# A change to a kernel

A Trainium2 kernel in raw Bass. Each change is traced through the code before it is run; then its result is given, and at the end why.

## The inputs

The reference program's inputs, by name, type and shape:

~~~text
L0_attn_x: float32 [8, 1024, 256]
L0_attn_W_kv: float32 [256, 64]
L0_attn_g_kv: float32 [64]
L0_attn_W_kdec: float32 [64, 256]
L0_attn_W_vdec: float32 [64, 256]
L0_attn_W_q: float32 [256, 128]
L0_attn_W_qdec: float32 [128, 256]
L0_attn_W_krope: float32 [256, 512]
L0_attn_W_qrope: float32 [128, 512]
L0_attn_W_o: float32 [256, 256]
L0_ffn_W: float32 [256, 256]
L0_ffn_b: float32 [256]
L0_ffn_R: float32 [8, 256]
L0_ffn_A: float32 [8, 16, 256]
L0_ffn_B: float32 [8, 256, 16]
~~~

## The kernel

This version passes the check below. Parts that the changes do not touch are left out, as marked.

~~~python
from contextlib import ExitStack
import concourse.bass as bass
from concourse import mybir
F32 = mybir.dt.float32
F32R = mybir.dt.float32r
BF16 = mybir.dt.bfloat16
U32 = mybir.dt.uint32
ALU = mybir.AluOpType
ACT = mybir.ActivationFunctionType
AX_X = mybir.AxisListType.X
P = 128
B, T, D = 8, 1024, 256
H, DC, DR, DV = 16, 16, 32, 16
DQ = DC + DR
QR, KR = 128, 64
E, R = 8, 16
ER = E * R
KD = D // P
TB = T // P
HQ = 4
NQ = H // HQ
GT = 4
HALF = 512
WIDE = 256
PQ, PKR, PKC, PV_ = 0, HQ * DQ, HQ * DQ + HQ * DR, HQ * DQ + HQ * DR + HQ * DC
HLW = ER + E
STGW = 3 * P + 1
LN_EPS, RMS_EPS, GATE_EPS = 1e-5, 1e-6, 1e-6
NEG = -3.0e38
SCALE = float(DQ) ** -0.5
ATT = []
for h2 in range(T // HALF):
# ... lines 33 to 35 left out
NS = len(ATT)
UNITS = NS * HQ
DIAG = [s for s in range(NS) if ATT[s][4]]
HALF_END = [max(s for s in range(NS) if ATT[s][0] == h2) for h2 in range(2)]
MXC = []
# ... lines 41 to 46 left out
NM = len(MXC)
ODD = 64
SHIFT = ODD + DQ
HT = TB // 2
JOB_A, JOB_C = "before attention", "after attention"
USES = {JOB_A: 12, JOB_C: 9}
RT = 9
def mx_steps(i):
    return [m for m in range(NM) if MXC[m][1] == i]
LENGTH = 64
PROBS = 3
DVE_COST = {"low_half": 0.65, "mx_fold": 0.2, "o_read": 0.65, "o_rcp": 0.3, "o_mul": 0.4, "o_turn": 0.7, "stats": 0.7,
            "aggr": 0.5, "norm": 0.7, "wo": 0.7, "route": 0.25, "gated": 0.4, "y": 0.7, "ss": 0.2}
O_PARTS = ("o_read", "o_rcp", "o_mul", "o_turn")
def plan(att, proj, job, tail, load_cur):
    at = []
    def put(when, *step):
        at.append((when, len(at), step))
    cost = [ATT[n // HQ][3] + 60 for n in range(UNITS)]
    start = [LENGTH * sum(cost[:n]) / sum(cost) for n in range(UNITS + 1)]
    if tail:
        put(start[1], "pv_tail")
        for n, part in enumerate(O_PARTS):
            put(start[1] + (1.2 * n if att else 0) + 0.1, part, 1)
    if job:
        put(0 if att else start[1] + 0.3, "x_load")
    if att:
        for n in range(UNITS):
            put(start[n], "score", n // HQ, n % HQ)
        for s in range(NS - 1):
            put(start[HQ * (s + 1)] + 2.0, "pv", s)
        for n, part in enumerate(O_PARTS):
            put(start[HQ * (HALF_END[0] + 1)] + 2.1 + 1.2 * n, part, 0)
    if job:
        c = job == JOB_C
        if c:
            put(9.5, "wo", 0)
            put(11.5, "wo", 1)
        u = 13.5 if c else 6.5
        for k in range(1 if c else 2):
            put(u + 34 * k - 1, "stats", k, 0)
            put(u + 34 * k, "stats", k, 1)
            put(u + 34 * k + 1, "aggr", k)
            put(u + 34 * k + 3.5, "norm", k, 0)
            put(u + 34 * k + 4.5, "norm", k, 1)
        for k in range(2):
            put(u + 6.5 + 2 * k, "tr", k)
            put(u + 10.5 + 2 * k, "low", k)
            put(u + 30 + 2 * k, "y", k)
        for k in range(RT):
            put(u + 14 + 1.2 * k, "route", k)
        put(u + 25, "gated")
        put(u + 28, "gated_tr")
        put(u + 33.5, "x_store")
        if not c:
            put(u + 40, "tr2", 0)
            put(u + 42.5, "tr2", 1)
            put(u + 45, "qc")
            put(u + 47.5, "kv")
            put(u + 50, "ss")
            put(u + 52.5, "nx_store")
    if proj:
        items = [("low_half", 0, 0), ("low_half", 0, 1)]
        for i in range(TB):
# ... lines 111 to 115 left out
            items += [("low_half", i + 1, 1)] if i + 1 < TB else []
            items += [("mx", m) for m in ms[half:]]
            items += [("mx_fold", i // HT)] if i % HT == HT - 1 else []
        own = [DVE_COST[n] if n != "mx" else 0.25 + MXC[m][4] / 960 for n, m, *_ in items]
        others = sorted((w, DVE_COST[x[0]]) for w, _, x in at if x[0] in DVE_COST)
        now, end = 5.0, 62.0
        scale = (end - now - sum(d for _, d in others)) / sum(own)
        for (n, k, *e), d in zip(items, own):
            while others and others[0][0] <= now:
                now += others.pop(0)[1]
            put(now, n, k, *e)
            if n == "low_half" and e[0] == 0:
                put(max(now - 5.5, 0), "proj", k)
                put(max(now - 1.3, 0), "turn", k)
            elif n == "low_half":
                if k % HT == HT - 1:
                    put(now + 0.1, "k2", k // HT)
# ... lines 133 to 137 left out
                put(now + 1.6, "shift", k)
            now += d * scale
    if load_cur:
        put(60, "load_cur")
    return [step for _, _, step in sorted(at)]
TP_USES = [(n, a[0]) for n, *a in plan(True, True, None, True, False) if n in ("turn", "mx_turn")]
def tp_use(t, name, k):
    return len(TP_USES) * (t.g + 1) + TP_USES.index((name, k))
def zero(n):
    return isinstance(n, int) and n == 0
def first(t, g):
    return isinstance(t.g, int) and t.g == g
def first_turn(t):
    return first(t, 0)
def first_proj(t):
    return first(t, -1)
class Turn:
    def __init__(self, b, q, att=True, proj=True, load_cur=None, job=None, tail=True, J=0, w=0, JA=0, JC=0, prev=None):
        self.b, self.q, self.g = b, q, NQ * b + q
        self.att, self.proj, self.job, self.tail = att, proj, job, tail
        self.J, self.w, self.JA, self.JC, self.prev = J, w, JA, JC, prev
        self.load_cur = q == 2 if load_cur is None else load_cur
        self.steps = plan(att, proj, job, tail, self.load_cur)
def turns_before():
    none = dict(att=False, proj=False, tail=False)
    return [
        Turn(-1, 0, **none, job=JOB_A, J=0, w=0, JA=0),
        Turn(-1, 1, **none, job=JOB_A, J=1, w=12, JA=1, prev=JOB_A),
        Turn(-1, 2, **none),
        Turn(-1, 3, att=False, tail=False),
    ]
def turns_of(b, first=False, last=False):
    if first:
        J, w = 2, 24
    elif last:
        J, w = 4 * b - 2, 48 + 42 * (b - 1) - 24
    else:
        J, w = 4 * b, 48 + 42 * (b - 1)
    out = []
    for q in range(NQ):
        a = q < 2
        job = None if (a and last) or (not a and first) else (JOB_A if a else JOB_C)
        prev = JOB_A if (first or 0 < q < 3) else JOB_C
        if last and q == 2:
            prev = JOB_C
        out.append(Turn(b, q, proj=not (last and q == 3), load_cur=q == 2 and not last, job=job,
                        tail=not (first and q == 0), J=J + q, w=w + (12 * q if a else 24 + 9 * (q - 2)),
                        JA=2 * (b + 1) + q, JC=2 * (b - 1) + q - 2, prev=prev))
    return out
def turns_after():
    none = dict(att=False, proj=False)
    w = 48 + 42 * (B - 2) + 18
    return [
        Turn(B, 0, **none, tail=True, job=JOB_C, J=4 * B - 2, w=w, JC=2 * (B - 1), prev=JOB_C),
        Turn(B, 1, **none, tail=False, job=JOB_C, J=4 * B - 1, w=w + 9, JC=2 * B - 1, prev=JOB_C),
    ]
def build(nc, x, w1, bt, bias, wkvq, wkr, wkv, g_kv, wq, wo, cos, sin, out):
    with ExitStack() as ctx:
        def sb(name, shape, dt=F32):
            return ctx.enter_context(nc.sbuf_tensor(name, shape, dt))
        def bank(name, n=1):
            return ctx.enter_context(nc.psum_tensor(name, [P, n, HALF], F32))
        def sem(name):
            return ctx.enter_context(nc.semaphore(name))
        x1_d = nc.dram_tensor("x1_scratch", (2 * B, P, GT, D), F32).ap()
        nx_d = nc.dram_tensor("nx_scratch", (2, P, GT, STGW), F32).ap()
        kv_d = nc.dram_tensor("kv_scratch", (2, KR, GT, P), F32).ap()
        sh_d = nc.dram_tensor("shift_scratch", (2, HQ * HT, P), F32).ap()
        ao_d = nc.dram_tensor("ao_scratch", (B, D, T), F32).ap()
# ... lines 207 to 209 left out
        ones = sb("ones", [P, 2])
# ... lines 211 to 217 left out
        wkvq_s = sb("wkvq_s", [P, KD, KR + QR])
        wkr_s = sb("wkr_s", [P, KD, NQ, HQ * DR])
        wkv_s = sb("wkv_s", [KR, NQ, 2 * HQ * DC])
        wq_s = sb("wq_s", [P, NQ, HQ * DQ])
        wo_s = sb("wo_s", [P, KD, D])
        cos_s = sb("cos_s", [P, TB, DR])
        sin_s = sb("sin_s", [P, TB, DR])
        g_s = sb("g_s", [KR, 1])
        st = [sb(f"st{i}", [P, 2, HQ, T], F32R) for i in range(2)]
        k2_st = [sb(f"k2_st{i}", [P, HQ, T], F32R) for i in range(2)]
# ... lines 228 to 240 left out
        cur = sb("cur", [P, TB, STGW])
        kvc = sb("kvc", [KR, TB, P])
# ... lines 243 to 248 left out
        stg = sb("stg", [P, GT, STGW])
        kvs = sb("kvs", [KR, GT, P])
# ... lines 251 to 275 left out
        tp_b = bank("tp_b")
        wj_b = bank("wj_b")
        w_in = sem("w_in")
        const = sem("const")
        prep = sem("prep")
        x_in, ao_in = sem("x_in"), sem("ao_in")
        stored, nx_out, ao_out = sem("stored"), sem("nx_out"), sem("ao_out")
        cur_in = sem("cur_in")
        k2_in, shift_in, shift_out = sem("k2_in"), sem("shift_in"), sem("shift_out")
        st_full, exp_done, masked = sem("st_full"), sem("exp_done"), sem("masked")
        pv_done, o_read, o_rcp, o_nrm, o_ready = (sem("pv_done"), sem("o_read"), sem("o_rcp"), sem("o_nrm"),
# ... lines 287 to 298 left out
        exped = sem("exped")
        rcd, gates, gated = sem("rcd"), sem("gates"), sem("gated")
        ss_read, r_done = sem("ss_read"), sem("r_done")
        N_W = 11
        block = ctx.enter_context(nc.Block())
        def walk(eng, turn):
            for t in turns_before() + turns_of(0, first=True):
                turn(t)
            with eng.Fori(1, B - 1) as b:
                for t in turns_of(b):
                    turn(t)
            for t in turns_of(B - 1, last=True) + turns_after():
                turn(t)
        def stand_dve(c):
            nc.vector.tensor_copy(tick[:, c:c + 1], ones[:, 0:1])
        def stand_pool(c):
            nc.gpsimd.tensor_tensor(tick[:, c:c + 1], powers[:, 0:1], powers[:, 1:2], ALU.add)
        def f32(tensor):
            return tensor[tuple(slice(None) for _ in tensor.shape)].bitcast(F32)
        def heads(tensor, e, k):
            return tensor.rearrange("p s (y e) t -> p s y e t", e=2)[:, :, :, e, P * k:P * k + P]
        def job_use(t, name, k):
            order = ["tr0", "tr1", "low0", "low1", "gated_tr0", "y0", "y1"]
            if t.job == JOB_A:
                order += ["tr20", "tr21", "qc0", "kv0", "ss0"]
            else:
                order = ["wo0", "wo1"] + order
            return t.w + order.index(f"{name}{k}")
        @block.sync
        def _(sp):
            sp.dma_start(w1_s[:, :, :], w1.rearrange("(k p) n -> p k n", p=P)).then_inc(w_in, 16)
            sp.dma_start(bt_s[:, :], bt).then_inc(w_in, 16)
            sp.dma_start(hb_s[:, :], bias.rearrange("(a n) -> a n", a=1).to_broadcast([P, D])).then_inc(w_in, 16)
            sp.dma_start(wkvq_s[:, :, :], wkvq.rearrange("(k p) n -> p k n", p=P)).then_inc(w_in, 16)
            sp.dma_start(wkr_s[:, :, :, :], wkr.rearrange("(k p) q n -> p k q n", p=P)).then_inc(w_in, 16)
            sp.dma_start(wkv_s[:, :, :], wkv).then_inc(w_in, 16)
            sp.dma_start(g_s[:, :], g_kv).then_inc(w_in, 16)
            sp.dma_start(wq_s[:, :, :], wq).then_inc(w_in, 16)
            sp.dma_start(wo_s[:, :, :], wo.rearrange("(k p) n -> p k n", p=P)).then_inc(w_in, 16)
            sp.dma_start(cos_s[:, :, :], cos).then_inc(w_in, 16)
            sp.dma_start(sin_s[:, :, :], sin).then_inc(w_in, 16)
            def turn(t):
                g, b, q = t.g, t.b, t.q
                u = q % 2
                for name, *arg in t.steps:
                    if name == "x_load":
                        if t.prev is not None:
                            sp.wait_ge(stored, 16 * t.J)
                        if t.prev == JOB_A:
                            sp.wait_ge(normed[1], t.JA if t.job == JOB_A else 2 * b + 4)
                        if t.job == JOB_A:
                            sp.dma_start(xa[:, :, :], x_g[t.JA]).then_inc(x_in, 16)
                        else:
                            sp.dma_start(xa[:, :, :], x1_d[t.JC]).then_inc(x_in, 16)
                            sp.wait_ge(ao_out, 128 * NQ * b)
                            sp.wait_ge(wj_full, t.w)
# ... lines 355 to 358 left out
                    elif name == "x_store":
                        sp.wait_ge(wj_free, job_use(t, "y", 1) + 1)
                        if t.job == JOB_A:
                            sp.dma_start(x1_d[t.JA], xa[:, :, :]).then_inc(stored, 16)
                        else:
                            sp.dma_start(out_g[t.JC], xa[:, :, :]).then_inc(stored, 16)
                    elif name == "nx_store":
                        sp.wait_ge(r_done, t.JA + 1)
                        sp.wait_ge(wj_free, job_use(t, "kv", 0) + 1)
                        if not (isinstance(b, int) and b < 0):
                            sp.wait_ge(cur_in, 32 * (b + 1))
                        sp.dma_start(nx_d[q], stg[:, :, :]).then_inc(nx_out, 16)
                        sp.dma_start(kv_d[q], kvs[:, :, :]).then_inc(nx_out, 16)
                    elif name == "load_cur":
                        sp.wait_ge(nx_out, 64 * (b + 2))
                        if not (isinstance(b, int) and b < 0):
                            sp.wait_ge(wp_full, TB * NQ * (b + 1))
                            sp.wait_ge(wp_read, TB * NQ * (b + 1))
                        sp.dma_start(cur[:, :, :].rearrange("p (h t) n -> p h t n", h=2),
                                     nx_d.rearrange("h p t n -> p h t n")).then_inc(cur_in, 16)
                        sp.dma_start(kvc[:, :, :].rearrange("p (h t) n -> p h t n", h=2),
                                     kv_d.rearrange("h p t n -> p h t n")).then_inc(cur_in, 16)
                    elif name == "k2":
                        h2, v = arg[0], (q + 1) % 2
                        sp.wait_ge(tp_free, tp_use(t, "turn", HT * h2 + HT - 1) + 1)
                        k1, k2, cols = f32(st[v])[:, 1], f32(k2_st[v]), slice(HALF * h2, HALF * (h2 + 1))
                        sp.dma_start(k2[0:DQ, :, cols], k1[ODD:SHIFT, :, cols]).then_inc(k2_in, 16)
                        sp.dma_start(k2[ODD:SHIFT, :, cols], k1[0:DQ, :, cols]).then_inc(k2_in, 16)
                    elif name == "shift":
                        h2, v = arg[0], (q + 1) % 2
# ... lines 389 to 404 left out
            sp.wait_ge(stored, 16 * 4 * B)
            sp.wait_ge(nx_out, 64 * B)
            sp.wait_ge(ao_out, 128 * NQ * B)
        @block.tensor
        def _(pe):
            pe.wait_ge(w_in, 16 * N_W)
            pe.wait_ge(const, 10)
            pe.wait_ge(prep, 2)
            def turn(t):
                g, b, q = t.g, t.b, t.q
                u = q % 2
                for name, *arg in t.steps:
                    g, q = t.g, t.q
                    if name == "score":
# ... lines 419 to 421 left out
                        if j == 0 and a == 0:
                            pe.wait_ge(shift_in, 16 * (2 * g + h2 + 1))
                            pe.wait_ge(k2_in, 32 * (2 * g + h2 + 1))
                        if not (first_turn(t) and HQ * s + a < 2):
                            pe.wait_ge(exp_done, i - 1)
                        w = max(n, WIDE)
                        dst = st_b[:, a % 2, HALF - w:HALF]
# ... lines 429 to 431 left out
                        nc.tensor.matmul(dst, k2_st[u][0:SHIFT, a, P * j:P * j + P],
                                         q_st[u][0:SHIFT, a, q0:q0 + w], start=False, stop=True).then_inc(st_full, 1)
                    elif name in ("pv", "pv_tail"):
                        s, g, q = (arg[0], t.g, t.q) if name == "pv" else (NS - 1, t.g - 1, (t.q - 1) % NQ)
# ... lines 436 to 447 left out
                    elif name == "mx":
# ... lines 449 to 451 left out
                        if m == 0 or MXC[m - 1][1] != i:
                            pe.wait_ge(tp_free, tp_use(t, "turn", i) + 1)
                        if not (first_proj(t) and m < 2):
                            pe.wait_ge(mx_done, NM * (g + 1) + m - 1)
                        w = max(n, min(WIDE, k0 + n))
                        nc.tensor.matmul(mx_b[:, m % 2, HALF - w:HALF], q_st[v][0:SHIFT, a, P * i:P * i + P],
                                         k1_st[v][0:SHIFT, a, k0 + n - w:k0 + n], start=True, stop=True).then_inc(mx_full, 1)
                    elif name == "mx_turn":
                        h2 = arg[0]
                        pe.wait_ge(mx_folded, 2 * (g + 1) + h2 + 1)
                        pe.wait_ge(tp_free, tp_use(t, name, h2))
                        nc.tensor.transpose(tp_b[0:HQ * HT, 0, 0:P], mxf[:, HQ * HT * h2:HQ * HT * (h2 + 1)],
                                            ident[:, :]).then_inc(tp_full, 1)
                    elif name == "proj":
                        k = arg[0]
                        i = TB * (g + 1) + k
                        r = (q + 1) % NQ
                        if k == 0:
                            pe.wait_ge(cur_in, 32 * (b + 1 if q < 3 else b + 2))
                        if not (first_proj(t) and k == 0):
                            pe.wait_ge(wp_read, i)
                        nc.tensor.matmul(wp_b[:, 0, PQ:PKR], cur[:, k, 2 * P:3 * P], wq_s[:, r, :],
                                         start=True, stop=True)
# ... lines 475 to 477 left out
                        nc.tensor.matmul(wp_b[:, 0, PKC:PKC + 2 * HQ * DC], kvc[:, k, :], wkv_s[:, r, :],
                                         start=True, stop=True).then_inc(wp_full, 1)
                    elif name == "turn":
                        k = arg[0]
                        i = TB * (g + 1) + k
                        pe.wait_ge(roped, i + 1)
                        n = tp_use(t, name, k)
                        if not zero(n):
                            pe.wait_ge(tp_free, n)
                        flat = qk[:, k % 2, :, :].rearrange("p h c -> p (h c)")
                        for c in range(HALF // P):
                            last = nc.tensor.transpose(tp_b[:, 0, P * c:P * c + P], flat[:, P * c:P * c + P], ident[:, :])
                        last.then_inc(tp_full, 1)
                    elif name in ("wo", "tr", "low", "gated_tr", "y", "tr2", "qc", "kv", "ss"):
# ... lines 492 to 518 left out
                        elif name == "gated_tr":
                            pe.wait_ge(gated, t.J + 1)
                            for tk in range(GT):
                                last = nc.tensor.transpose(wj[:, P * tk:P * tk + P], gh[:, tk, :], ident[:, :])
# ... lines 523 to 527 left out
                                    nc.tensor.matmul(dst, xt[:, tk, kk, :], w1_s[:, kk, 0:D], start=(kk == 0), stop=False)
                                last = nc.tensor.matmul(dst, ght[:, P * tk:P * tk + P], bt_s[:, :], start=False, stop=True)
                        elif name == "qc":
                            for kk in range(KD):
                                last = nc.tensor.matmul(wj[:, :].rearrange("p (t c) -> p t c", c=P),
                                                        wkvq_s[:, kk, KR:KR + QR],
                                                        stg[:, :, kk * P:(kk + 1) * P], start=(kk == 0), stop=(kk == KD - 1))
# ... lines 535 to 545 left out
        @block.scalar
        def _(act):
            act.wait_ge(const, 10)
            def turn(t):
                g, b, q = t.g, t.b, t.q
                for name, *arg in t.steps:
                    if name == "score":
                        s, a = arg
                        n = ATT[s][3]
                        act.wait_ge(st_full, UNITS * g + HQ * s + a + 1)
                        if a == 0 and not (first_turn(t) and s < PROBS):
                            act.wait_ge(pv_done, NS * g + s - PROBS + 1)
                        nc.scalar.activation(probs[:, s % PROBS, a, 0:n], st_b[:, a % 2, HALF - n:HALF], ACT.Exp,
                                             scale=SCALE).then_inc(exp_done, 1)
                    elif name == "proj":
                        k = arg[0]
                        i = TB * (g + 1) + k
                        r = (q + 1) % NQ
                        act.wait_ge(wp_full, i + 1)
                        if not (first_proj(t) and k < 2):
                            act.wait_ge(tp_full, (tp_use(t, "turn", k - 2) if k > 1 else
                                                  tp_use(t, "turn", TB - 2 + k) - len(TP_USES)) + 1)
                        d = qk[:, k % 2, :, :]
# ... lines 569 to 575 left out
                        nc.scalar.activation(v_s[r][:, k, :, 0:DV],
                                             src[:, PV_:PV_ + HQ * DV].rearrange("p (a c) -> p a c", c=DV), ACT.Copy,
                                             scale=rms).then_inc(wp_read, 1)
                    elif name == "turn":
                        k = arg[0]
                        i = TB * (g + 1) + k
                        act.wait_ge(tp_full, tp_use(t, name, k) + 1)
                        for e in range(2):
                            rows = slice(ODD * e, ODD * e + DQ)
                            nc.scalar.activation(heads(st[(q + 1) % 2][rows], e, k),
                                                 tp_b[rows, 0, :].rearrange("p (s y n) -> p s y n", s=2, n=P),
                                                 ACT.Copy).then_inc(hi_done, 1)
                    elif name in ("tr", "low", "gated_tr", "tr2", "qc", "kv"):
                        k = arg[0] if arg else 0
                        act.wait_ge(wj_full, job_use(t, name, k) + 1)
                        wj = wj_b[:, 0, :]
                        if name == "tr":
# ... lines 593 to 598 left out
                        elif name == "tr2":
                            if k == 0 and not (isinstance(t.JA, int) and t.JA == 0):
                                act.wait_ge(nx_out, 32 * t.JA)
                            dst = stg[:, 2 * k:2 * k + 2, 0:2 * P]
                            src = wj.rearrange("p (t n) -> p t n", n=2 * P)
                        elif name == "qc":
                            dst, src = stg[:, :, 2 * P:3 * P], wj.rearrange("p (t n) -> p t n", n=P)
                        elif name == "kv":
                            nc.scalar.activation(kvs[:, :, :].rearrange("p t n -> p (t n)"), wj[0:KR, :], ACT.Copy)
                            dst, src = ksq[:, :], wj[0:KR, :]
                        nc.scalar.activation(dst, src, ACT.Square if name == "kv" else ACT.Copy).then_inc(wj_free, 1)
                    elif name == "route" and arg[0] == 3:
                        act.wait_ge(rt, RT * t.J + 3)
                        nc.scalar.activation(ex[:, :, :], ls[:, :, :], ACT.Exp).then_inc(exped, 1)
            walk(act, turn)
        @block.vector
        def _(dve):
            nc.vector.memset(o_b[:, :, :], 0.0).then_inc(const, 1)
            nc.vector.memset(mx_s[:, :, :], NEG).then_inc(const, 1)
            for i in range(2):
                nc.vector.memset(f32(st[i])[ODD - 32:ODD, :, :, :], 0.0)
                nc.vector.memset(f32(k2_st[i])[ODD - 32:ODD, :, :], 0.0)
                nc.vector.memset(f32(st[i])[P - 32:P, 1, :, :], 1.0)
            nc.vector.memset(qk[:, :, :, :], 0.0)
            nc.vector.memset(ones[:, :], 1.0).then_inc(const, 1)
            dve.wait_ge(w_in, 16 * N_W)
            nc.vector.tensor_scalar(hb_s[:, :], hb_s[:, :], 0.5, None, ALU.mult).then_inc(prep, 1)
            nc.vector.tensor_scalar(wkv_s[:, :, :], wkv_s[:, :, :], g_s[:, 0:1], None, ALU.mult).then_inc(prep, 1)
            dve.wait_ge(prep, 2)
            dve.wait_ge(const, 10)
            def turn(t):
                g, b, q = t.g, t.b, t.q
                for name, *arg in t.steps:
                    if name == "mx":
# ... lines 633 to 639 left out
                        if diag:
                            nc.vector.tensor_tensor_reduce(src, src, tri[:, HALF - n:HALF], 1.0, NEG, ALU.add,
                                                           ALU.max, dst).then_inc(mx_done, 1)
                        else:
                            nc.vector.tensor_reduce(dst, src, AX_X, ALU.max).then_inc(mx_done, 1)
                    elif name == "mx_fold":
                        h2 = arg[0]
                        n = 2 * (g + 1) + h2
                        dve.wait_ge(mx_done, NM * (g + 1) + max(mx_steps(HT * h2 + HT - 1)) + 1)
                        rows = slice(HQ * HT * h2, HQ * HT * (h2 + 1))
                        nc.vector.tensor_reduce(mxf[:, rows], mx_s[:, rows, :], AX_X, ALU.max).then_inc(mx_folded, 1)
# ... lines 651 to 728 left out
                    elif name == "route":
# ... lines 730 to 766 left out
                        elif k == 8:
                            dve.wait_ge(rt, n + 8)
                            nc.vector.scalar_tensor_tensor(out=den[:, :], in0=se[:, :], scalar=GATE_EPS, in1=sm[:, :],
                                                           op0=ALU.mult, op1=ALU.add).then_inc(rt, 1)
                    elif name == "gated":
                        dve.wait_ge(rt, RT * t.J + 9)
                        nc.vector.reciprocal(rc[:, :], den[:, :]).then_inc(rcd, 1)
                        dve.wait_ge(rcd, t.J + 1)
                        nc.vector.tensor_tensor(gate[:, :, :], em[:, :, :],
                                                rc[:, :].unsqueeze(2).to_broadcast([P, GT, E]), ALU.mult).then_inc(gates, 1)
                    elif name == "y":
                        k = arg[0]
# ... lines 779 to 781 left out
                        d = xa[:, 2 * k:2 * k + 2, :].rearrange("p t n -> p (t n)")
                        nc.vector.scalar_tensor_tensor(out=d, in0=wj_b[:, 0, :], scalar=0.5, in1=d, op0=ALU.mult,
                                                       op1=ALU.add).then_inc(wj_free, 1)
                    elif name == "ss":
                        dve.wait_ge(wj_full, job_use(t, name, 0) + 1)
                        nc.vector.tensor_scalar(ssv[:, :], wj_b[:, 0, 0:GT], 1.0 / KR, RMS_EPS, ALU.mult,
                                                ALU.add).then_inc(wj_free, 1)
            walk(dve, turn)
        @block.gpsimd
        def _(pool):
# ... lines 792 to 794 left out
            nc.gpsimd.iota(iota[:, :], pattern=[[1, E]], base=0, channel_multiplier=0,
                           allow_small_or_imprecise_dtypes=True).then_inc(const, 1)
            for i in range(NQ):
                last = nc.gpsimd.memset(v_s[i][:, :, :, :], 1.0)
            last.then_inc(const, 1)
            pool.wait_ge(const, 8)
            nc.gpsimd.affine_select(out=ident[:, :], in_=ident[:, :], compare_op=ALU.not_equal, fill=1.0, base=0,
                                    pattern=[[-1, P]], channel_multiplier=1).then_inc(const, 1)
            nc.gpsimd.affine_select(out=tri[:, HALF - P:HALF], in_=tri[:, HALF - P:HALF], compare_op=ALU.is_ge,
                                    fill=-1.0e38, base=0, pattern=[[-1, P]], channel_multiplier=1).then_inc(const, 1)
            pool.wait_ge(const, 10)
            pool.wait_ge(w_in, 16 * N_W)
            pool.wait_ge(prep, 2)
            def turn(t):
                g, b, q = t.g, t.b, t.q
                for name, *arg in t.steps:
                    if name == "score" and arg[1] == HQ - 1 and ATT[arg[0]][4]:
                        s = arg[0]
                        pool.wait_ge(exp_done, UNITS * g + HQ * (s + 1))
                        stand_pool(8 + DIAG.index(s))
                        d = probs[:, s % PROBS, :, 0:P]
                        nc.gpsimd.affine_select(out=d, in_=d, compare_op=ALU.is_ge, fill=0.0, base=0,
                                                pattern=[[0, HQ], [1, P]], channel_multiplier=-1).then_inc(masked, 1)
                    elif name == "proj":
                        k = arg[0]
                        i = TB * (g + 1) + k
                        pool.wait_ge(wp_read, i + 1)
                        d = qk[:, k % 2, :, :]
                        cs = cos_s[:, k, :].unsqueeze(1).to_broadcast([P, 2 * HQ, DR])
                        sn = sin_s[:, k, :].unsqueeze(1).to_broadcast([P, 2 * HQ, DR])
                        hd, rot_cos, rot_sin = DR // 2, rot_c[:, k % 2], rot_s[:, k % 2]
                        nc.gpsimd.tensor_tensor(rot_cos, d[:, :, DC:DQ], cs, ALU.mult)
                        nc.gpsimd.tensor_tensor(rot_sin[:, :, 0:hd], d[:, :, DC + hd:DQ], sn[:, :, 0:hd], ALU.mult)
                        nc.gpsimd.tensor_tensor(rot_sin[:, :, hd:DR], d[:, :, DC:DC + hd], sn[:, :, hd:DR],
                                                ALU.mult).then_inc(rot1, 1)
                        pool.wait_ge(rot1, i + 1)
                        nc.gpsimd.tensor_tensor(d[:, :, DC:DQ], rot_cos, rot_sin,
                                                ALU.add).then_inc(roped, 1)
                    elif name == "aggr":
                        k = arg[0]
                        n = t.JA if k else t.J
                        pool.wait_ge(stat2[k], n + 1)
                        stand_pool(6)
                        nc.gpsimd.tensor_scalar(ve[:, :], mv[:, :, 1], LN_EPS, None, ALU.add).then_inc(rv[k], 1)
                        pool.wait_ge(rv[k], n + 1)
                        nc.gpsimd.tensor_tensor(rs[:, :], ve[:, :], powers[:, :], ALU.pow).then_inc(rstd[k], 1)
                    elif name == "norm" and tuple(arg) == (0, 1):
                        pool.wait_ge(normed[0], t.J + 1)
                        nc.gpsimd.tensor_tensor(xa[:, :, :], xa[:, :, :],
                                                hb_s[:, :].unsqueeze(1).to_broadcast([P, GT, D]),
                                                ALU.add).then_inc(biased, 1)
                    elif name == "gated":
                        pool.wait_ge(gates, t.J + 1)
                        nc.gpsimd.tensor_tensor(gh.rearrange("p t (e r) -> p t e r", r=R),
                                                hl[:, :, 0:ER].rearrange("p t (e r) -> p t e r", r=R),
                                                gate[:, :, :].unsqueeze(3).to_broadcast([P, GT, E, R]),
                                                ALU.mult).then_inc(gated, 1)
                    elif name == "ss":
                        pool.wait_ge(wj_free, job_use(t, name, 0) + 1)
                        nc.gpsimd.tensor_tensor(stg[:, :, 3 * P], ssv[:, :], powers[:, :], ALU.pow).then_inc(r_done, 1)
            walk(pool, turn)
def kernel(L0_attn_x, L0_attn_W_kv, L0_attn_g_kv, L0_attn_W_kdec, L0_attn_W_vdec, L0_attn_W_q, L0_attn_W_qdec,
# ... lines 857 to 864 left out
    cos, sin = np.cos(emb), np.sin(emb)
# ... lines 866 to 885 left out
    args = [nc.dram_tensor(k, v.shape, F32, kind="ExternalInput").ap() for k, v in arrays.items()]
    out = nc.dram_tensor("out_y", (B * T, D), F32, kind="ExternalOutput").ap()
# ... lines 888 to 892 left out
~~~

## The check

Each version is built for the chip and then run in the instruction-level simulator with its race detector on. The run must end, and the outputs must be finite and agree with the reference within bounds. A version can fail by a data race, a semaphore race, a deadlock, NaN or inf, wrong values, a read of memory that it has not written, or a refusal by the build. The simulator fills memory that was never written with NaN and refuses most reads of bytes that still belong to an earlier tile.

## Change 1, to the kernel above

~~~diff
--- before.py
+++ after.py
@@ -58,53 +58,56 @@
 DVE_COST = {"low_half": 0.65, "mx_fold": 0.2, "o_read": 0.65, "o_rcp": 0.3, "o_mul": 0.4, "o_turn": 0.7, "stats": 0.7,
             "aggr": 0.5, "norm": 0.7, "wo": 0.7, "route": 0.25, "gated": 0.4, "y": 0.7, "ss": 0.2}
 O_PARTS = ("o_read", "o_rcp", "o_mul", "o_turn")
-def plan(att, proj, job, tail, load_cur):
+W = {'unit': 60, 'o_gap': 1.2, 'pv': 2.0, 'wo': 9.5, 'y_gap': 2.0, 'wo_lag': 2.0, 'job': 6.5, 'norm': 3.5, 'tr': 3.0, 'tr_gap': 2.0, 'y_end': 34.0, 'y_lag': 2.0, 'route': 14.0, 'route_gap': 1.2, 'gated': 2.0, 'q_gap': 2.5, 'mx': 0.25, 'mx_from': 5.0, 'mx_to': 62.0, 'proj': 6.5, 'turn': 1.3}
+def plan(att, proj, job, tail, load_cur, first_proj=False):
     at = []
     def put(when, *step):
         at.append((when, len(at), step))
-    cost = [ATT[n // HQ][3] + 60 for n in range(UNITS)]
+    cost = [ATT[n // HQ][3] + W['unit'] for n in range(UNITS)]
     start = [LENGTH * sum(cost[:n]) / sum(cost) for n in range(UNITS + 1)]
     if tail:
         put(start[1], "pv_tail")
         for n, part in enumerate(O_PARTS):
-            put(start[1] + (1.2 * n if att else 0) + 0.1, part, 1)
+            put(start[1] + (W['o_gap'] * n if att else 0) + 0.1, part, 1)
     if job:
         put(0 if att else start[1] + 0.3, "x_load")
     if att:
         for n in range(UNITS):
             put(start[n], "score", n // HQ, n % HQ)
         for s in range(NS - 1):
-            put(start[HQ * (s + 1)] + 2.0, "pv", s)
+            put(start[HQ * (s + 1)] + W['pv'], "pv", s)
         for n, part in enumerate(O_PARTS):
-            put(start[HQ * (HALF_END[0] + 1)] + 2.1 + 1.2 * n, part, 0)
+            put(start[HQ * (HALF_END[0] + 1)] + W['pv'] + 0.1 + W['o_gap'] * n, part, 0)
     if job:
         c = job == JOB_C
         if c:
-            put(9.5, "wo", 0)
-            put(11.5, "wo", 1)
-        u = 13.5 if c else 6.5
+            put(W['wo'], "wo", 0)
+            put(W['wo'] + W['y_gap'], "wo", 1)
+        u = W['wo'] + W['y_gap'] + W['wo_lag'] if c else W['job']
         for k in range(1 if c else 2):
-            put(u + 34 * k - 1, "stats", k, 0)
-            put(u + 34 * k, "stats", k, 1)
-            put(u + 34 * k + 1, "aggr", k)
-            put(u + 34 * k + 3.5, "norm", k, 0)
-            put(u + 34 * k + 4.5, "norm", k, 1)
+            v = u + (W['y_end'] if k else 0)
+            put(v - 1, "stats", k, 0)
+            put(v, "stats", k, 1)
+            put(v + 1, "aggr", k)
+            put(v + W['norm'], "norm", k, 0)
+            put(v + W['norm'] + 1, "norm", k, 1)
         for k in range(2):
-            put(u + 6.5 + 2 * k, "tr", k)
-            put(u + 10.5 + 2 * k, "low", k)
-            put(u + 30 + 2 * k, "y", k)
+            put(u + W['norm'] + W['tr'] + W['tr_gap'] * k, "tr", k)
+            put(u + W['norm'] + W['tr'] + W['tr_gap'] * (k + 2), "low", k)
+            put(u + W['y_end'] - W['y_lag'] + W['y_gap'] * (k - 1), "y", k)
         for k in range(RT):
-            put(u + 14 + 1.2 * k, "route", k)
-        put(u + 25, "gated")
-        put(u + 28, "gated_tr")
-        put(u + 33.5, "x_store")
+            put(u + W['route'] + W['route_gap'] * k, "route", k)
+        put(u + W['route'] + W['route_gap'] * RT, "gated")
+        put(u + W['y_end'] - W['y_lag'] - W['y_gap'] - W['gated'], "gated_tr")
+        put(u + W['y_end'] - 1.5, "x_store")
         if not c:
-            put(u + 40, "tr2", 0)
-            put(u + 42.5, "tr2", 1)
-            put(u + 45, "qc")
-            put(u + 47.5, "kv")
-            put(u + 50, "ss")
-            put(u + 52.5, "nx_store")
+            v = u + W['y_end'] + W['norm'] + W['tr']
+            put(v, "tr2", 0)
+            put(v + W['q_gap'], "tr2", 1)
+            put(v + W['q_gap'] * 2, "qc")
+            put(v + W['q_gap'] * 3, "kv")
+            put(v + W['q_gap'] * 4, "ss")
+            put(v + W['q_gap'] * 4 + 2, "nx_store")
     if proj:
         items = [("low_half", 0, 0), ("low_half", 0, 1)]
         for i in range(TB):
@@ -116,17 +119,19 @@
             items += [("low_half", i + 1, 1)] if i + 1 < TB else []
             items += [("mx", m) for m in ms[half:]]
             items += [("mx_fold", i // HT)] if i % HT == HT - 1 else []
-        own = [DVE_COST[n] if n != "mx" else 0.25 + MXC[m][4] / 960 for n, m, *_ in items]
+        own = [DVE_COST[n] if n != "mx" else W['mx'] + MXC[m][4] / 960 for n, m, *_ in items]
         others = sorted((w, DVE_COST[x[0]]) for w, _, x in at if x[0] in DVE_COST)
-        now, end = 5.0, 62.0
+        now, end = W['mx_from'], W['mx_to']
         scale = (end - now - sum(d for _, d in others)) / sum(own)
         for (n, k, *e), d in zip(items, own):
+            if first_proj and (n, k, *e) == ("low_half", HT, 0):
+                now = 2 * LENGTH
             while others and others[0][0] <= now:
                 now += others.pop(0)[1]
             put(now, n, k, *e)
             if n == "low_half" and e[0] == 0:
-                put(max(now - 5.5, 0), "proj", k)
-                put(max(now - 1.3, 0), "turn", k)
+                put(max(now - W['proj'], 0), "proj", k)
+                put(max(now - W['turn'], 0), "turn", k)
             elif n == "low_half":
                 if k % HT == HT - 1:
                     put(now + 0.1, "k2", k // HT)
@@ -138,7 +143,11 @@
                 put(now + 1.6, "shift", k)
             now += d * scale
     if load_cur:
-        put(60, "load_cur")
+        put(60, "load_cur", 0)
+        put(60, "load_cur", 1)
+    if first_proj:
+        put(0, "load_cur", 0)
+        put(1.5 * LENGTH, "load_cur", 1)
     return [step for _, _, step in sorted(at)]
 TP_USES = [(n, a[0]) for n, *a in plan(True, True, None, True, False) if n in ("turn", "mx_turn")]
 def tp_use(t, name, k):
@@ -152,19 +161,16 @@
 def first_proj(t):
     return first(t, -1)
 class Turn:
-    def __init__(self, b, q, att=True, proj=True, load_cur=None, job=None, tail=True, J=0, w=0, JA=0, JC=0, prev=None):
+    def __init__(self, b, q, att=True, proj=True, load_cur=False, job=None, tail=True, J=0, w=0, JA=0, JC=0, prev=None):
         self.b, self.q, self.g = b, q, NQ * b + q
         self.att, self.proj, self.job, self.tail = att, proj, job, tail
         self.J, self.w, self.JA, self.JC, self.prev = J, w, JA, JC, prev
-        self.load_cur = q == 2 if load_cur is None else load_cur
-        self.steps = plan(att, proj, job, tail, self.load_cur)
+        self.steps = plan(att, proj, job, tail, load_cur, self.g == -1 if isinstance(b, int) else False)
 def turns_before():
     none = dict(att=False, proj=False, tail=False)
     return [
         Turn(-1, 0, **none, job=JOB_A, J=0, w=0, JA=0),
-        Turn(-1, 1, **none, job=JOB_A, J=1, w=12, JA=1, prev=JOB_A),
-        Turn(-1, 2, **none),
-        Turn(-1, 3, att=False, tail=False),
+        Turn(-1, 3, att=False, tail=False, job=JOB_A, J=1, w=12, JA=1, prev=JOB_A),
     ]
 def turns_of(b, first=False, last=False):
     if first:
@@ -276,6 +282,9 @@
         tp_b = bank("tp_b")
         wj_b = bank("wj_b")
         w_in = sem("w_in")
+        w2_in = sem("w2_in")
+        blanked = sem("blanked")
+        folded = sem("folded")
         const = sem("const")
         prep = sem("prep")
         x_in, ao_in = sem("x_in"), sem("ao_in")
@@ -299,7 +308,7 @@
         exped = sem("exped")
         rcd, gates, gated = sem("rcd"), sem("gates"), sem("gated")
         ss_read, r_done = sem("ss_read"), sem("r_done")
-        N_W = 11
+        N_W, N_W2 = 3, 8
         block = ctx.enter_context(nc.Block())
         def walk(eng, turn):
             for t in turns_before() + turns_of(0, first=True):
@@ -329,14 +338,15 @@
             sp.dma_start(w1_s[:, :, :], w1.rearrange("(k p) n -> p k n", p=P)).then_inc(w_in, 16)
             sp.dma_start(bt_s[:, :], bt).then_inc(w_in, 16)
             sp.dma_start(hb_s[:, :], bias.rearrange("(a n) -> a n", a=1).to_broadcast([P, D])).then_inc(w_in, 16)
-            sp.dma_start(wkvq_s[:, :, :], wkvq.rearrange("(k p) n -> p k n", p=P)).then_inc(w_in, 16)
-            sp.dma_start(wkr_s[:, :, :, :], wkr.rearrange("(k p) q n -> p k q n", p=P)).then_inc(w_in, 16)
-            sp.dma_start(wkv_s[:, :, :], wkv).then_inc(w_in, 16)
-            sp.dma_start(g_s[:, :], g_kv).then_inc(w_in, 16)
-            sp.dma_start(wq_s[:, :, :], wq).then_inc(w_in, 16)
-            sp.dma_start(wo_s[:, :, :], wo.rearrange("(k p) n -> p k n", p=P)).then_inc(w_in, 16)
-            sp.dma_start(cos_s[:, :, :], cos).then_inc(w_in, 16)
-            sp.dma_start(sin_s[:, :, :], sin).then_inc(w_in, 16)
+            def load_attention():
+                sp.dma_start(wkvq_s[:, :, :], wkvq.rearrange("(k p) n -> p k n", p=P)).then_inc(w2_in, 16)
+                sp.dma_start(wkr_s[:, :, :, :], wkr.rearrange("(k p) q n -> p k q n", p=P)).then_inc(w2_in, 16)
+                sp.dma_start(wkv_s[:, :, :], wkv).then_inc(w2_in, 16)
+                sp.dma_start(g_s[:, :], g_kv).then_inc(w2_in, 16)
+                sp.dma_start(wq_s[:, :, :], wq).then_inc(w2_in, 16)
+                sp.dma_start(wo_s[:, :, :], wo.rearrange("(k p) n -> p k n", p=P)).then_inc(w2_in, 16)
+                sp.dma_start(cos_s[:, :, :], cos).then_inc(w2_in, 16)
+                sp.dma_start(sin_s[:, :, :], sin).then_inc(w2_in, 16)
             def turn(t):
                 g, b, q = t.g, t.b, t.q
                 u = q % 2
@@ -348,6 +358,8 @@
                             sp.wait_ge(normed[1], t.JA if t.job == JOB_A else 2 * b + 4)
                         if t.job == JOB_A:
                             sp.dma_start(xa[:, :, :], x_g[t.JA]).then_inc(x_in, 16)
+                            if zero(t.J):
+                                load_attention()
                         else:
                             sp.dma_start(xa[:, :, :], x1_d[t.JC]).then_inc(x_in, 16)
                             sp.wait_ge(ao_out, 128 * NQ * b)
@@ -366,18 +378,19 @@
                         sp.wait_ge(r_done, t.JA + 1)
                         sp.wait_ge(wj_free, job_use(t, "kv", 0) + 1)
                         if not (isinstance(b, int) and b < 0):
-                            sp.wait_ge(cur_in, 32 * (b + 1))
-                        sp.dma_start(nx_d[q], stg[:, :, :]).then_inc(nx_out, 16)
-                        sp.dma_start(kv_d[q], kvs[:, :, :]).then_inc(nx_out, 16)
+                            sp.wait_ge(cur_in, 64 * (b + 1))
+                        sp.dma_start(nx_d[q % 2], stg[:, :, :]).then_inc(nx_out, 16)
+                        sp.dma_start(kv_d[q % 2], kvs[:, :, :]).then_inc(nx_out, 16)
                     elif name == "load_cur":
-                        sp.wait_ge(nx_out, 64 * (b + 2))
+                        h2 = arg[0]
+                        n = 2 * (b + 1) + h2 + 1
+                        sp.wait_ge(nx_out, 32 * n)
                         if not (isinstance(b, int) and b < 0):
                             sp.wait_ge(wp_full, TB * NQ * (b + 1))
                             sp.wait_ge(wp_read, TB * NQ * (b + 1))
-                        sp.dma_start(cur[:, :, :].rearrange("p (h t) n -> p h t n", h=2),
-                                     nx_d.rearrange("h p t n -> p h t n")).then_inc(cur_in, 16)
-                        sp.dma_start(kvc[:, :, :].rearrange("p (h t) n -> p h t n", h=2),
-                                     kv_d.rearrange("h p t n -> p h t n")).then_inc(cur_in, 16)
+                        cols = slice(HT * h2, HT * (h2 + 1))
+                        sp.dma_start(cur[:, cols, :], nx_d[h2]).then_inc(cur_in, 16)
+                        sp.dma_start(kvc[:, cols, :], kv_d[h2]).then_inc(cur_in, 16)
                     elif name == "k2":
                         h2, v = arg[0], (q + 1) % 2
                         sp.wait_ge(tp_free, tp_use(t, "turn", HT * h2 + HT - 1) + 1)
@@ -409,7 +422,6 @@
         def _(pe):
             pe.wait_ge(w_in, 16 * N_W)
             pe.wait_ge(const, 10)
-            pe.wait_ge(prep, 2)
             def turn(t):
                 g, b, q = t.g, t.b, t.q
                 u = q % 2
@@ -466,8 +478,10 @@
                         k = arg[0]
                         i = TB * (g + 1) + k
                         r = (q + 1) % NQ
-                        if k == 0:
-                            pe.wait_ge(cur_in, 32 * (b + 1 if q < 3 else b + 2))
+                        if first_proj(t) and k == 0:
+                            pe.wait_ge(folded, 1)
+                        if k % HT == 0:
+                            pe.wait_ge(cur_in, 64 * (b + 1 if q < 3 else b + 2) - (32 if k == 0 else 0))
                         if not (first_proj(t) and k == 0):
                             pe.wait_ge(wp_read, i)
                         nc.tensor.matmul(wp_b[:, 0, PQ:PKR], cur[:, k, 2 * P:3 * P], wq_s[:, r, :],
@@ -528,6 +542,8 @@
                                     nc.tensor.matmul(dst, xt[:, tk, kk, :], w1_s[:, kk, 0:D], start=(kk == 0), stop=False)
                                 last = nc.tensor.matmul(dst, ght[:, P * tk:P * tk + P], bt_s[:, :], start=False, stop=True)
                         elif name == "qc":
+                            if zero(t.J):
+                                pe.wait_ge(w2_in, 16 * N_W2)
                             for kk in range(KD):
                                 last = nc.tensor.matmul(wj[:, :].rearrange("p (t c) -> p t c", c=P),
                                                         wkvq_s[:, kk, KR:KR + QR],
@@ -546,6 +562,12 @@
         @block.scalar
         def _(act):
             act.wait_ge(const, 10)
+            for stack, row, factor in ((st[0].rearrange("p s a t -> p (s a t)"), ODD - 32, 0.0),
+                                       (k2_st[0].rearrange("p a t -> p (a t)"), ODD - 32, 0.0),
+                                       (st[0].rearrange("p s a t -> p (s a t)")[:, HQ * T:], P - 32, 1.0)):
+                rows = stack[row:row + 32]
+                last = nc.scalar.activation(rows, ones[row:row + 32, 0:1].to_broadcast(rows.shape), ACT.Copy, scale=factor)
+            last.then_inc(blanked, 1)
             def turn(t):
                 g, b, q = t.g, t.b, t.q
                 for name, *arg in t.steps:
@@ -580,6 +602,8 @@
                         k = arg[0]
                         i = TB * (g + 1) + k
                         act.wait_ge(tp_full, tp_use(t, name, k) + 1)
+                        if k == 0 and isinstance(g, int) and g < 1:
+                            act.wait_ge(blanked, g + 2)
                         for e in range(2):
                             rows = slice(ODD * e, ODD * e + DQ)
                             nc.scalar.activation(heads(st[(q + 1) % 2][rows], e, k),
@@ -615,16 +639,11 @@
         def _(dve):
             nc.vector.memset(o_b[:, :, :], 0.0).then_inc(const, 1)
             nc.vector.memset(mx_s[:, :, :], NEG).then_inc(const, 1)
-            for i in range(2):
-                nc.vector.memset(f32(st[i])[ODD - 32:ODD, :, :, :], 0.0)
-                nc.vector.memset(f32(k2_st[i])[ODD - 32:ODD, :, :], 0.0)
-                nc.vector.memset(f32(st[i])[P - 32:P, 1, :, :], 1.0)
             nc.vector.memset(qk[:, :, :, :], 0.0)
             nc.vector.memset(ones[:, :], 1.0).then_inc(const, 1)
             dve.wait_ge(w_in, 16 * N_W)
             nc.vector.tensor_scalar(hb_s[:, :], hb_s[:, :], 0.5, None, ALU.mult).then_inc(prep, 1)
-            nc.vector.tensor_scalar(wkv_s[:, :, :], wkv_s[:, :, :], g_s[:, 0:1], None, ALU.mult).then_inc(prep, 1)
-            dve.wait_ge(prep, 2)
+            dve.wait_ge(prep, 1)
             dve.wait_ge(const, 10)
             def turn(t):
                 g, b, q = t.g, t.b, t.q
@@ -782,6 +801,15 @@
                         d = xa[:, 2 * k:2 * k + 2, :].rearrange("p t n -> p (t n)")
                         nc.vector.scalar_tensor_tensor(out=d, in0=wj_b[:, 0, :], scalar=0.5, in1=d, op0=ALU.mult,
                                                        op1=ALU.add).then_inc(wj_free, 1)
+                    elif name == "load_cur" and first_proj(t) and arg[0] == 0:
+                        dve.wait_ge(w2_in, 16 * N_W2)
+                        nc.vector.tensor_scalar(wkv_s[:, :, :], wkv_s[:, :, :], g_s[:, 0:1], None,
+                                                ALU.mult).then_inc(folded, 1)
+                    elif name == "load_cur" and first_proj(t) and arg[0] == 1:
+                        nc.vector.memset(f32(st[1])[ODD - 32:ODD, :, :, :], 0.0)
+                        nc.vector.memset(f32(k2_st[1])[ODD - 32:ODD, :, :], 0.0)
+                        nc.vector.memset(f32(st[1])[P - 32:P, 1, :, :], 1.0).then_inc(blanked, 1)
+                        dve.wait_ge(blanked, 2)
                     elif name == "ss":
                         dve.wait_ge(wj_full, job_use(t, name, 0) + 1)
                         nc.vector.tensor_scalar(ssv[:, :], wj_b[:, 0, 0:GT], 1.0 / KR, RMS_EPS, ALU.mult,
@@ -803,8 +831,7 @@
             nc.gpsimd.affine_select(out=tri[:, HALF - P:HALF], in_=tri[:, HALF - P:HALF], compare_op=ALU.is_ge,
                                     fill=-1.0e38, base=0, pattern=[[-1, P]], channel_multiplier=1).then_inc(const, 1)
             pool.wait_ge(const, 10)
-            pool.wait_ge(w_in, 16 * N_W)
-            pool.wait_ge(prep, 2)
+            pool.wait_ge(prep, 1)
             def turn(t):
                 g, b, q = t.g, t.b, t.q
                 for name, *arg in t.steps:
@@ -818,6 +845,8 @@
                     elif name == "proj":
                         k = arg[0]
                         i = TB * (g + 1) + k
+                        if first_proj(t) and k == 0:
+                            pool.wait_ge(w2_in, 16 * N_W2)
                         pool.wait_ge(wp_read, i + 1)
                         d = qk[:, k % 2, :, :]
                         cs = cos_s[:, k, :].unsqueeze(1).to_broadcast([P, 2 * HQ, DR])
~~~

### Trace

1. The hunks in order.
 - `W` table: `plan` constants are named. Changed values include: proj lead 5.5→6.5, x_store u+33.5→u+32.5, tr2 u+40→u+40.5, gated u+25→u+24.8.
 - `plan(..., first_proj)`: `now = 2 * LENGTH` before `low_half HT`, plus two `load_cur` steps with an index.
 - `Turn`/`turns_before`: four opening turns become two; job J=1 moves into g=-1.
 - Semaphores `w2_in`, `blanked`, `folded`; `N_W, N_W2 = 3, 8`; eight weight loads move behind the first x load.
 - `nx_store` and `load_cur`: halves of `cur`/`kvc`, `nx_d[q % 2]`, `cur_in` now 64 per batch.
 - PE: waits on `folded`, on `cur_in` per half, and on `w2_in` at `qc`; wait on `prep` removed.
 - ACT: blanks `st[0]` and `k2_st[0]`. DVE: blanks `st[1]` and `k2_st[1]` later, and folds `wkv_s` later. Pool: `prep` 1 and a `w2_in` wait.

2. Weights. Do any readers of the eight late tensors precede their arrival? PE waits `w2_in, 16 * N_W2` = 128 at `qc` of J=0, ahead of its first read of `wkvq_s`. `wq_s`, `wkr_s` and `wo_s` are read later on PE. `wkv_s` is scaled by DVE after `w2_in` 128, and PE proj 0 waits `folded, 1`. Pool reads `cos_s`/`sin_s` after its own `w2_in` wait. 128 is the sum of all eight loads, so no subset meets it. `hb_s` on Pool is covered by `prep, 1`, which DVE gives after `w_in` 48. Closed.

3. Blanking. ACT writes rows 32:64 of `st[0]` and `k2_st[0]`, and rows 96:128 of slot 1 (columns from `HQ*T`), reading `ones` after `const` 10; the DVE memset of `ones` is one of those ten. The broadcast free size is 8192, below the 64K the Trainium skill gives for ScalarE in SBUF. Scale 0.0 or 1.0 on ones gives the former values. Output is F32R, as in the existing `turn` copies.

4. Who overwrites the blanked rows first? At g=-1, `(q+1)%2` = 0, and ACT waits `blanked` ≥ 1 before rows 0:48 and 64:112. At g=0 the target is `st[1]` and the wait is 2. Could DVE's increment meet the wait for 1? DVE blanks at time 96, in the step after its first low halves; those split the transposes that ACT turns 0 to 3 read. Their waits are left out. If they hold DVE behind ACT turn 0, which comes after ACT's wait, this does not become a finding. `k2_st[0]` is filled by DMA after `tp_free` of turn 3, downstream of ACT turn 0. `st[1]` has no reader before g=0.

5. Opening turns. Turn g=-4 makes JA=0; turn g=-1 has q=3, J=1, w=12, JA=1. `nx_d[3 % 2]` is half 1, and q=0 gives half 0. `load_cur 0` at time 0 waits `nx_out` 32, from the store of the previous turn. `load_cur 1` at 96 waits 64; nx_store stands at 6.5+34+3.5+3+10+2 = 59 in the same turn, ahead of it. No cycle on SP.

6. Does PE block the job that feeds its second half? Proj 4 stands at or after 121.5, past `ss` at 57. Proj 0 waits `folded`, and DVE folds at time 0 before its low halves. DVE needs only `w2_in`, issued a turn earlier. Closed.

7. Transpose order. `TP_USES` comes from a plan with no job; is the order kept in the new turn? Low half 4 jumps to 128 and takes all remaining other work at once; the fold of half 0 follows it, then low half 5. Job A without attention costs 10.85, between no work and the 14.95 of job A with attention, so the scale lies between those of turns that already ran. The exact time of `mx_turn` is left out; nothing printed reorders it.

8. The proj lead of 6.5. In g=-1, with scale near 1.1, low halves 0 to 3 start near 5, 8.8, 13.4 and 17.3; projs fall near 0, 2.3, 6.9, 10.8 and turns near 3.7, 7.5, 12.1. PE proj k waits ACT proj k-1, which waits PE turn k-3. Proj 3 near 10.8 follows turn 0 at 3.7. No loop of waits.

9. Buffer reuse of `nx_d`, `cur`. At b=0 the store of JA=2 waits `cur_in` 64, both halves of the earlier load. Load at b=0 waits `nx_out` 96 and 128. Can the store of JA=3 supply part of 96? ACT `tr2` of JA=3 waits `nx_out, 32 * t.JA` = 96 first, so it cannot. Overwriting `cur` waits `wp_full` and `wp_read` 32·(b+1), the whole of turn q=2. Closed.

10. The half wait: `64 * (...) - (32 if k == 0 else 0)`. In g=-1 the first 32 belong to load 0 alone: SP issues k2 half 0, which waits `tp_free` of turn 3, before load 1. In steady turns both halves are issued at 60 of q=2, four DMAs on one queue and one semaphore. At b=0, q=3, k=0 PE waits 96. Could one DMA of each half make it 96? The Trainium skill says completion is not FIFO per issuing engine, and warns against DMAs in flight sharing a semaphore. On the chip, then, this wait is not a proof that half 0 has landed.

11. The same shape is visible elsewhere: `k2_in` receives 32 per half, and PE's score waits `32 * (2 * g + h2 + 1)` for half 0 when half 1 may be in flight on the same SP queue. A wait that separates those could be in the omitted SP lines. If none is there, the check accepts increments of one queue in issue order. The printed lines do not settle which; the suspicion in step 10 stays open.

12. Schedule shifts. `y` stays at u+30 and u+32; x_store at u+32.5 still follows and waits `wj_free`. `gated` at u+24.8 follows route 8 at u+23.6. Each keeps its semaphore wait.

13. Forecast. Deadlock, uninitialised reads and late weights all close. The riskiest new access is PE's read of `cur` half 0 at q=3 behind `cur_in` 64(b+2)-32, protected only if the four loads of one SP queue count in order, the reliance that `k2_in` also shows. A pass is somewhat more likely than not, with a semaphore race as the main alternative.

Verdict before the run: it passes the check (chance of passing: 57 in 100).

### Result

The version failed with a semaphore race.

~~~text
SemaphoreRace: PE (I-2854) waits for semaphore $111 cur_in >= 96, which can be met by SP (I-185) (incremented it to 80), SP (I-186) (incremented it to 96) and also by SP (I-190) (incremented it to 112), SP (I-191) (incremented it to 128): on hardware the wait may pass after either.
~~~

## Trying a fix

Step 10 named this fault and left it open. The PE wait on `cur_in` for 96 counts the half 0 DMAs, I-185 (80) and I-186 (96), but I-190 (112) and I-191 (128) of half 1 increment the same semaphore unordered. Each half needs its own semaphore.

~~~diff
--- before.py
+++ after.py
@@ -290,5 +290,5 @@
         x_in, ao_in = sem("x_in"), sem("ao_in")
         stored, nx_out, ao_out = sem("stored"), sem("nx_out"), sem("ao_out")
-        cur_in = sem("cur_in")
+        cur_in = [sem("cur_in0"), sem("cur_in1")]
         k2_in, shift_in, shift_out = sem("k2_in"), sem("shift_in"), sem("shift_out")
         st_full, exp_done, masked = sem("st_full"), sem("exp_done"), sem("masked")
@@ -379,5 +379,5 @@
                         sp.wait_ge(wj_free, job_use(t, "kv", 0) + 1)
                         if not (isinstance(b, int) and b < 0):
-                            sp.wait_ge(cur_in, 64 * (b + 1))
+                            sp.wait_ge(cur_in[q % 2], 32 * (b + 1))
                         sp.dma_start(nx_d[q % 2], stg[:, :, :]).then_inc(nx_out, 16)
                         sp.dma_start(kv_d[q % 2], kvs[:, :, :]).then_inc(nx_out, 16)
@@ -390,6 +390,6 @@
                             sp.wait_ge(wp_read, TB * NQ * (b + 1))
                         cols = slice(HT * h2, HT * (h2 + 1))
-                        sp.dma_start(cur[:, cols, :], nx_d[h2]).then_inc(cur_in, 16)
-                        sp.dma_start(kvc[:, cols, :], kv_d[h2]).then_inc(cur_in, 16)
+                        sp.dma_start(cur[:, cols, :], nx_d[h2]).then_inc(cur_in[h2], 16)
+                        sp.dma_start(kvc[:, cols, :], kv_d[h2]).then_inc(cur_in[h2], 16)
                     elif name == "k2":
                         h2, v = arg[0], (q + 1) % 2
@@ -482,5 +482,5 @@
                             pe.wait_ge(folded, 1)
                         if k % HT == 0:
-                            pe.wait_ge(cur_in, 64 * (b + 1 if q < 3 else b + 2) - (32 if k == 0 else 0))
+                            pe.wait_ge(cur_in[k // HT], 32 * (b + 1 if q < 3 else b + 2))
                         if not (first_proj(t) and k == 0):
                             pe.wait_ge(wp_read, i)
~~~

Each semaphore now gains 32 per batch from exactly two DMAs, and every wait asks for the full sum. The next load of a half waits for `wp_full` and `wp_read` of turn q=2, so its increments follow the PE waits. A store to `nx_d[q % 2]` waits only for the load that read that half. One more semaphore is used, and a left-out line naming `cur_in` would break. A later fault hidden behind this one, perhaps on `blanked`, is the larger risk. Chance of passing: 77 in 100.

The patched version passed the check.

The pass confirms that one semaphore per half removes the race and that no further fault, on `blanked` or elsewhere, was hidden behind it in this check; the patched version was not run on a chip. It cures the fault and adds no order: both halves may still be in flight together, and nothing of the change is given up. The narrower wait at `nx_store` was not tested alone. The try says that each half needs its own semaphore, which is too strict: by the settled rule, a wait on SP for half 0's count before it issues half 1 would also order the increments. That variant was not run, and it would keep the two halves from being in flight together.

## Why change 1 failed

The settled rule decides the case: an increment of a DMA that a wait did not count, and that the waiting engine does not already know, is safe only if it is ordered after the wait or after the increments counted. Half 1's are ordered after neither, since completion is not FIFO per issuing engine (the Trainium skill's page on DMA). Before the change, PE waited for the full sum of both loads, `32 * (b + 1 if q < 3 else b + 2)`. By that page, a chip could feed PE stale `cur` or `kvc`.

The trace in hindsight. Step 13 went wrong, and step 11 opened the way to it. Step 10 had found the very wait, its value and the skill's warning. Step 11 then left open that "the check accepts increments of one queue in issue order", on the strength of a resemblance to `k2_in`, and step 13 turned that into a forecast of a pass. The message refutes that possibility: all the increments it names are SP's.

The printed code was enough. Between `load_cur` 0 and `load_cur` 1, SP has no wait on `cur_in`, and the sum issued by then exceeds what PE awaits. The printed `k2_in` wait for half 0 may be for a part too, but its surrounding SP lines are partly left out, so it could not serve as evidence. The patched version keeps those `k2_in` lines.

To carry over. When one load is split into parts that stay in flight together on one DMA semaphore, compare each wait with the sum of all increments that may have been issued by then; a wait for less than that sum does not say which part landed, even on a single issuing queue, unless the increments it leaves out are ordered after the wait or after the ones it counts.
